# A change to a kernel

A Trainium2 kernel in raw Bass. Each change is traced through the code before it is run; then its result is given, and at the end why.

## The inputs

From the reference program:

~~~python
kernel_name = 'mk_adaln_ffn_d2_seqx_r8_da0e74'
~~~

The reference program's inputs, by name, type and shape:

~~~text
x: float32 [128, 32, 128]
fside_BxS_0: float32 [128, 32]
cond_1024: float32 [128, 128]
L0_ffn_gate_weight: float32 [8, 128]
L0_ffn_gate_bias: float32 [8]
L0_ffn_up_weights: float32 [8, 64, 128]
L0_ffn_down_weights: float32 [8, 128, 64]
L0_ffn_shared_up_weight: float32 [256, 128]
L0_ffn_shared_down_weight: float32 [128, 256]
L1_cond_Wz: float32 [256, 128]
L1_cond_bz: float32 [128]
L1_cond_Wr: float32 [256, 128]
L1_cond_br: float32 [128]
L1_cond_Wh: float32 [256, 128]
L1_cond_bh: float32 [128]
L1_cond_Wp: float32 [128, 128]
L1_cond_bp: float32 [128]
L1_ffn_ln1_w: float32 [128]
L1_ffn_ln1_b: float32 [128]
L1_ffn_w_qkv: float32 [128, 384]
L1_ffn_w_proj: float32 [128, 128]
L1_ffn_ln2_w: float32 [128]
L1_ffn_ln2_b: float32 [128]
L1_ffn_gate_w: float32 [128, 8]
L1_ffn_gate_b: float32 [8]
L1_ffn_w1: float32 [8, 128, 512]
L1_ffn_w2: float32 [8, 512, 128]
~~~

## The kernel

This version passes the check below. Parts that the changes do not touch are left out, as marked.

~~~python
import concourse.bass as bass
from concourse import mybir
from contextlib import ExitStack
F32 = mybir.dt.float32
BF16 = mybir.dt.bfloat16
I32 = mybir.dt.int32
ALU = mybir.AluOpType
ACT = mybir.ActivationFunctionType
AX = mybir.AxisListType
P = 128
B, N, D = 128, 32, 128
T = B * N
G = T // P
BG = P // N
MU, TOL, EPS, ITERS = 0.1, 1e-9, 1e-12, 31
class Memory:
    def __init__(self, nc, ctx):
        self.nc, self.ctx = nc, ctx
    def sb(self, name, shape, dt=F32):
        return self.ctx.enter_context(self.nc.sbuf_tensor(name, shape, dt))
    def ps(self, name, shape, dt=F32):
        return self.ctx.enter_context(self.nc.psum_tensor(name, shape, dt))
    def sem(self, name):
        return self.ctx.enter_context(self.nc.semaphore(name))
class Chain:
    def __init__(self, eng, sem, start=0):
        self.eng, self.sem, self.n = eng, sem, start
    def step(self, ins):
        ins.then_inc(self.sem, 1)
        self.n = self.n + 1
        self.eng.wait_ge(self.sem, self.n)
# ... lines 32 to 38 left out
TJ = 4
def sinkhorn(nc, io, consts, K, KT, u_last, v_last, early, x_n):
# ... lines 41 to 45 left out
    with ExitStack() as ctx:
        mem = Memory(nc, ctx)
# ... lines 48 to 69 left out
        over = mem.sb("over", [P, 2, G])
# ... lines 71 to 78 left out
        s = {n: mem.sem("s_" + n) for n in ("made", "clear", "x_in0", "x_in1", "x_in2", "x_in3", "xt_in0", "xt_in1",
# ... lines 80 to 82 left out
        per_half = {n: [mem.sem(f"s_{n}{h}") for h in range(HALVES)]
# ... lines 84 to 94 left out
        with nc.Block() as block:
            @block.sync
            def _(sp):
# ... lines 98 to 113 left out
                sp.dma_start(early.gate_b[:], io["gate_b0"].broadcast_to([P, 8])).then_inc(early.gate_in, 16)
            @block.gpsimd
            def _(pool):
                g = nc.gpsimd
                c = Chain(pool, s["made"])
                for t, width in ((same_batch, N), (own_batch, 1)):
                    v = t[:].rearrange("p (b n) -> p b n", n=width)
                    c.step(g.memset(t[:], 1.0))
                    c.step(g.affine_select(out=v, in_=v, compare_op=ALU.is_ge, fill=0.0, base=0,
                                           pattern=[[-N, BG], [0, width]], channel_multiplier=1))
                    c.step(g.affine_select(out=v, in_=v, compare_op=ALU.is_ge, fill=0.0, base=N - 1,
                                           pattern=[[N, BG], [0, width]], channel_multiplier=-1))
                c.step(g.memset(ones[:], 1.0))
                c.step(g.memset(pick[:], 0.0))
                c.step(g.affine_select(out=pick[:], in_=pick[:], compare_op=ALU.not_equal, fill=1.0, base=0,
                                       pattern=[[-32, TJ], [-1, 16]], channel_multiplier=1))
# ... lines 130 to 132 left out
                c.step(g.iota(rounds[:], pattern=[[1, ITERS]], base=0, channel_multiplier=0,
                              allow_small_or_imprecise_dtypes=True))
                c.step(g.memset(ident[:], 0.0))
                c.step(g.affine_select(out=ident[:], in_=ident[:], compare_op=ALU.not_equal, fill=1.0,
                                       base=0, pattern=[[-1, P]], channel_multiplier=1))
                g.iota(early.prefer[:], pattern=[[-1, 8]], base=8, channel_multiplier=0,
                       allow_small_or_imprecise_dtypes=True).then_inc(early.pref, 1)
                pool.sem_inc(s["u_read"], 1)
                with nc.gpsimd.Fori(0, ITERS) as i:
# ... lines 142 to 144 left out
                    g.tensor_tensor(u_diff[:], u_hist[:, i + 1, :], u_hist[:, i, :], ALU.subtract).then_inc(s["diffed"], 1)
# ... lines 146 to 150 left out
            def _(act):
                fn = nc.scalar.activation
                for c in range(LOADS):
                    act.wait_ge(x_in[c], 16)
                    fn(K[:, c * W:(c + 1) * W], K[:, c * W:(c + 1) * W], ACT.Exp, scale=-1.0 / MU).then_inc(s["k_exp"], 1)
                for c in range(LOADS):
                    act.wait_ge(xt_in[c], 16)
                    fn(KT[:, c * W:(c + 1) * W], KT[:, c * W:(c + 1) * W], ACT.Exp, scale=-1.0 / MU).then_inc(s["kt_exp"], 1)
                act.wait_ge(s["made"], 15)
                for h in range(HALVES):
                    act.sem_inc(v_kept[h], 1)
                with nc.scalar.Fori(0, ITERS) as i:
                    act.wait_ge(s["diffed"], i + 1)
                    fn(over[:, 0, :], u_diff[:], ACT.Abs).then_inc(s["u_read"], 1)
                    act.wait_ge(s["u_read"], i + 2)
                    fn(over[:, 1, :], over[:, 0, :], ACT.Relu, bias=neg_tol[:],
                       accum_out=moved[:, bass.ds(i, 1)]).then_inc(s["judged"], 1)
# ... lines 168 to 172 left out
            def _(pe):
                mm = nc.tensor.matmul
                pe.wait_ge(s["made"], 15)
# ... lines 176 to 209 left out
            def _(dve):
# ... lines 211 to 214 left out
                for n in range(LOADS):
                    dve.wait_ge(s["k_exp"], n + 1)
                    v.tensor_reduce(ksum[:, n * GL:(n + 1) * GL], Kv[:, n * GL:(n + 1) * GL, :], AX.X, ALU.add).then_inc(s["ksums"], 1)
                dve.wait_ge(s["made"], 15)
# ... lines 219 to 224 left out
                for h in range(HALVES):
                    gs = slice(h * HG, (h + 1) * HG)
                    tt(diagonal(h), first_u[:, gs].rearrange("p (j i) -> p j i", i=TI)[:, :, :, None].broadcast_to([P, TJ, TI, BG]),
                       own_batch[:, None, None, :].broadcast_to([P, TJ, TI, BG]), ALU.mult).then_inc(u_ready[h], 1)
                v.tensor_scalar(least[:], own_sum[:], EPS, None, ALU.mult).then_inc(s["dve"], 1)
                tt(r_sum[:], r_t[:], own_sum[:], ALU.mult).then_inc(s["dve"], 1)
                tt(r_blk[:], r_t[:, :, None].broadcast_to([P, G, BG]),
                   own_batch[:, None, :].broadcast_to([P, G, BG]), ALU.mult).then_inc(s["dve"], 1)
# ... lines 233 to 236 left out
                def scale_by_c(n):
                    dve.wait_ge(s["kt_exp"], n + 1)
                    here = KTv[:, n * BL:(n + 1) * BL, :]
                    tt(here, here, c_t[:, n * BL:(n + 1) * BL, None].broadcast_to([P, BL, N]), ALU.mult).then_inc(s["kt_scaled"], 1)
# ... lines 241 to 247 left out
                def rows(h, i, c):
# ... lines 249 to 256 left out
                base = c.n
# ... lines 258 to 291 left out
class EarlyWeights:
    def __init__(self, mem):
# ... lines 294 to 303 left out
        self.gru_in = mem.sem("gru_in")
        self.ffn_in = mem.sem("ffn_in")
        self.gate_in = mem.sem("gate_in")
        self.pref = mem.sem("pref")
class LateWeights:
    COUNT = 6
    def __init__(self, mem):
# ... lines 311 to 316 left out
        self.loaded = mem.sem("late_in")
class Schedule:
    J, JR, STEPS = 6, 4, 4
# ... lines 320 to 357 left out
    def count(self, groups):
        order = [p for group in groups for p in group]
        return {p: k + 1 for k, p in enumerate(order)}
def plan_ffn_gru(nc, io, consts, K, KT, u_last, v_last, pt_n, x_n, x1, ys, early, late, w1, w2, w_ready):
    ident = consts.ident
    E, GE = 8, 4
# ... lines 364 to 366 left out
    Z, R, C = range(3)
    S = Schedule()
    J, JR, STEPS, QS, PAIRS, ORDER = S.J, S.JR, S.STEPS, S.QS, S.PAIRS, S.ORDER
# ... lines 370 to 373 left out
    with ExitStack() as ctx:
        mem = Memory(nc, ctx)
# ... lines 376 to 407 left out
        scaled, t_mm, pt_ready, turned, l_mm, scored, dve_s, weighed, w_mm, w_even, w_odd, w_out, w_back0, w_back1 = (
            mem.sem("p_" + n) for n in ("scaled", "t_mm", "pt_ready", "turned", "l_mm", "scored", "dve", "weighed", "w_mm",
                                        "w_even", "w_odd", "w_out", "w_back0", "w_back1"))
        w_back = (w_back0, w_back1)
        h_mm, y_mm, relu_done, squared, gated, y_read = (
            mem.sem("f_" + n) for n in ("h_mm", "y_mm", "relu_done", "squared", "gated", "y_read"))
        gates_mm, c_mm, p_mm, r_done, z_done, c_done, h_done, rh_done, y_done, own = (
            mem.sem("g_" + n) for n in ("gates_mm", "c_mm", "p_mm", "r_done", "z_done", "c_done", "h_done", "rh_done",
                                        "y_done", "own"))
        with nc.Block() as block:
            @block.sync
            def _(sp):
# ... lines 420 to 430 left out
                sp.dma_start(cw_d[:, W:T], cw_t[:, W:T]).then_inc(w_out, 16)
# ... lines 432 to 442 left out
                sp.dma_start(late.gate_b[:], io["gate_b1"].broadcast_to([P, 8])).then_inc(late.loaded, 16)
# ... lines 444 to 539 left out
            def _(act):
                fn = nc.scalar.activation
                def rectify(p):
# ... lines 543 to 549 left out
                    fn(relu[:, p % S.RELUS, :], ps_h[p % 2][:], ACT.Relu).then_inc(relu_done, 1)
                def square(p):
# ... lines 552 to 554 left out
                    fn(act2[:, p % SLOTS_H, :], relu[:, p % S.RELUS, :], ACT.Square).then_inc(squared, 1)
# ... lines 556 to 566 left out
                fn(scores[:], ps_l, ACT.Sigmoid).then_inc(scored, 1)
# ... lines 568 to 575 left out
                for t in range(N):
                    q, k = divmod(t, STEPS)
                    act.wait_ge(gates_mm, t * 2 + 1)
                    fn(gate[:, R, :], ps_r[:, 0:B], ACT.Sigmoid, bias=bias[:, R:R + 1]).then_inc(r_done, 1)
                    act.wait_ge(gates_mm, t * 2 + 2)
                    fn(gate[:, Z, :], ps_z[:, 0:B], ACT.Sigmoid, bias=bias[:, Z:Z + 1]).then_inc(z_done, 1)
                    act.wait_ge(c_mm, t + 1)
                    fn(gate[:, C, :], ps_c[t % 2][:, 0:B], ACT.Tanh, bias=bias[:, C:C + 1]).then_inc(c_done, 1)
                    ops = S.act_at[t]
                    if k == STEPS - 1 and q < QS - 1:
                        ffn(ops[:1])
                        act.wait_ge(p_mm, q + 1)
                        fn(h_in[:], ps_p[:, 0:B], ACT.Tanh, bias=bias[:, 3:4]).then_inc(h_done, 1)
# ... lines 589 to 592 left out
            def _(dve):
# ... lines 594 to 613 left out
                for c in range(G // CH + 1):
                    if c < G // CH:
                        tt(Kv[:, c * CH:(c + 1) * CH, :], Kv[:, c * CH:(c + 1) * CH, :],
                           u_last[:, c * CH:(c + 1) * CH, None].broadcast_to([P, CH, D]), ALU.mult).then_inc(scaled, 1)
                    if c >= 1:
                        b = c - 1
                        dve.wait_ge(t_mm, b + 1)
                        tt(KT[:, b * W:(b + 1) * W].rearrange("p (b n) -> p b n", n=N),
                           ps_t[b % 2][:].rearrange("p (b n) -> p b n", n=N),
                           v_last[:, b * CB:(b + 1) * CB, None].broadcast_to([P, CB, N]), ALU.mult).then_inc(pt_ready, 1)
# ... lines 624 to 642 left out
                for n in range(2):
# ... lines 644 to 647 left out
                    c.step(tt(hot[:, n], eq[:], top[:, :, None].broadcast_to([P, G, E]), ALU.is_equal))
# ... lines 649 to 653 left out
                c.step(v.tensor_reduce(top[:], cw[:], AX.X, ALU.add))
                c.step(v.tensor_scalar(top[:], top[:], 1e-20, None, ALU.add))
                c.step(v.reciprocal(top[:], top[:]))
                v.scalar_tensor_tensor(out=cw[:], in0=cw[:], scalar=2.5, in1=top[:, :, None].broadcast_to([P, G, E]),
# ... lines 658 to 670 left out
                for t in range(N):
# ... lines 672 to 683 left out
                    c.step(tt(kept[:], h, zh[:], ALU.subtract))
# ... lines 685 to 691 left out
class NormStats:
# ... lines 693 to 699 left out
    def variance(self, v, c):
        s = self.six
        c.step(v.tensor_tensor(self.mean[:], s[:, :, 1], s[:, :, 4], ALU.add))
        c.step(v.tensor_tensor(self.a[:], s[:, :, 1], s[:, :, 4], ALU.subtract))
# ... lines 704 to 707 left out
        c.step(v.scalar_tensor_tensor(out=self.var[:], in0=self.var[:], scalar=1.0 / D, in1=self.a[:],
                                      op0=ALU.mult, op1=ALU.add))
# ... lines 710 to 718 left out
def norm_first(nc, io, consts, ys, x1, y_nat, xn_t, rows, late):
    ident = consts.ident
    with ExitStack() as ctx:
        mem = Memory(nc, ctx)
# ... lines 723 to 727 left out
        y_mm, y_out, r_mm, r_out, stats, own, rooted, xh_done, x_mm, x_out = (
            mem.sem("a_" + n) for n in ("y_mm", "y_out", "r_mm", "r_out", "stats", "own", "rooted", "xh_done", "x_mm", "x_out"))
        with nc.Block() as block:
            @block.tensor
            def _(pe):
# ... lines 733 to 738 left out
                for c in range(CHUNKS):
                    if c < 2:
                        pe.wait_ge(y_out, CHUNKS - 1 + c)
                    else:
                        pe.wait_ge(r_out, c - 1)
# ... lines 744 to 754 left out
            def _(act):
                with nc.scalar.Fori(0, CHUNKS // 2) as q:
                    for k in range(2):
                        act.wait_ge(y_mm, q * 2 + k + 1)
                        nc.scalar.copy(y_nat[:, bass.ds((q * 2 + k) * TC, TC), :],
                                       ps_n[k][:].rearrange("p (t d) -> p t d", d=D)).then_inc(y_out, 1)
                def residual(c):
                    act.wait_ge(r_mm, c + 1)
                    nc.scalar.copy(rows[:, c * TC:(c + 1) * TC, RESID:RESID + D],
                                   ps_n[c % 2][:].rearrange("p (t d) -> p t d", d=D)).then_inc(r_out, 1)
# ... lines 765 to 767 left out
                nc.scalar.activation(st.root[:], st.var[:], ACT.Sqrt).then_inc(rooted, 1)
# ... lines 769 to 771 left out
                with nc.scalar.Fori(0, CHUNKS // 2) as q:
                    for k in range(2):
                        act.wait_ge(x_mm, q * 2 + k + 1)
                        nc.scalar.activation(xn_t[:, :, bass.ds((q * 2 + k) * TC, TC)].rearrange("p b t -> p t b"),
# ... lines 776 to 778 left out
            def _(dve):
# ... lines 780 to 791 left out
                for t in range(N):
                    v.tensor_scalar(xh[:, t, :], y_nat[:, t, :], st.mean[:, t:t + 1], st.rstd[:, t:t + 1],
                                    ALU.subtract, ALU.mult).then_inc(xh_done, 1)
def attention(nc, io, consts, xn_t, o_t, late):
# ... lines 796 to 799 left out
    J, R, DK = 4, 4, 8
    CT = CB * N
    SCALE = 1.0 / float(DK) ** 0.5
    with ExitStack() as ctx:
        mem = Memory(nc, ctx)
# ... lines 805 to 811 stand in the diff
        most = mem.sb("most", [P, R, GR * J])
        total = mem.sb("total", [P, 2, GR * J * R])
        prob = mem.sb("prob", [P, 2, GR * J, R, N])
        prob_t = mem.sb("prob_t", [P, GR, J, P])
# ... lines 816 to 822 left out
        (masks, qkv_mm, s_mm, t_mm, o_mm, qk_out, v_out, t_out, o_out, max_done, sub_done, exp_done, sum_done,
         inv_done, norm_done, vb_clear, begun) = (mem.sem("t_" + n) for n in names)
        scores_view = ps_s[:, :, 0:CT].rearrange("p r (a k) -> p r a k", k=N)
        with nc.Block() as block:
            @block.gpsimd
            def _(pool):
# ... lines 829 to 832 left out
                c.step(g.affine_select(out=block_mask[:], in_=block_mask[:], compare_op=ALU.is_ge, fill=0.0, base=0,
                                       pattern=[[-DK, J], [-J * DK, R]], channel_multiplier=1))
                c.step(g.affine_select(out=block_mask[:], in_=block_mask[:], compare_op=ALU.is_ge, fill=0.0,
                                       base=DK - 1, pattern=[[DK, J], [J * DK, R]], channel_multiplier=-1))
                with nc.gpsimd.Fori(0, NC // 2) as i:
                    for k in range(2):
                        pool.wait_ge(inv_done, i * 2 + k + 1)
                        e = prob[:, k].rearrange("p a r n -> p (a r) n")
                        g.tensor_tensor(e, e, total[:, k, :, None].broadcast_to([P, GR * J * R, N]),
                                        ALU.mult).then_inc(norm_done, 1)
            @block.tensor
            def _(pe):
                mm = nc.tensor.matmul
                def project(c):
                    x = xn_t[:, bass.ds(c * CB, CB), :]
# ... lines 848 to 850 left out
                def scores(c):
# ... lines 852 to 854 left out
                    for n in range(CB * R):
                            g, q, r = n // 16, (n + n // 4) % 4, n % 4
                            b = g * BG + q
                            rows = slice(32 * r, 32 * r + 32)
                            last = mm(ps_s[32 * q:32 * q + 32, r, g * P:(g + 1) * P], qs[rows, b, :],
                                      km[rows, b].rearrange("p j n -> p (j n)"), start=True, stop=True)
# ... lines 861 to 898 left out
                turn(NC - 1, 1)
                mix(NC - 1, 1)
            @block.scalar
# ... lines 902 to 908 stand in the diff
                    act.wait_ge(qkv_mm, c + 1)
                    nc.scalar.copy(qs[:].rearrange("p b n -> p (b n)"), ps_qk[:, 0, :])
                    for j in range(J):
                        last = fn(km[:, :, j, :], ps_qk[:, 1, :].rearrange("p (b n) -> p b n", n=N), ACT.Copy,
                                  scale=head_mask[:, j:j + 1])
# ... lines 914 to 918 left out
                def output(c):
                    act.wait_ge(o_mm, c + 1)
                    nc.scalar.copy(o_t[:, :, bass.ds(c * CB, CB)].rearrange("p n b -> p b n"),
                                   ps_o[:, 0:CT].rearrange("p (b n) -> p b n", n=N)).then_inc(o_out, 1)
                def body(c, k, before, after):
                    act.wait_ge(sub_done, c + 2)
                    e = prob[:, k].rearrange("p a r n -> p (a r n)")
                    fn(e, e, ACT.Exp, scale=SCALE).then_inc(exp_done, 1)
# ... lines 927 to 934 left out
                body(1, 1, True, True)
                with nc.scalar.Fori(1, NC // 2 - 1) as i:
                    body(i * 2, 0, True, True)
# ... lines 938 to 943 stand in the diff
            def _(dve):
                v = nc.vector
                dve.wait_ge(masks, 3)
                v.tensor_reduce(head_mask[:], block_mask[:], AX.X, ALU.add).then_inc(masks, 1)
                dve.sem_inc(sub_done, 1)
                dve.wait_ge(vb_clear, 1)
                def place_v(c, k):
                    dve.wait_ge(qkv_mm, c + 1)
                    for r in range(R):
                        rows = slice(32 * r, 32 * r + 32)
                        last = v.transpose(vb[rows, k, :, :, r, :].rearrange("p b j d -> p (b j) d"),
                                           ps_v[rows, 0:CT].rearrange("p (a d) -> p a d", d=DK))
                    last.then_inc(v_out, 1)
                def body(c, k, before, after):
                    dve.wait_ge(s_mm, c + 1)
                    v.tensor_reduce(most[:], scores_view, AX.X, ALU.max).then_inc(max_done, 1)
# ... lines 960 to 962 left out
                    v.tensor_tensor(prob[:, k].rearrange("p a r n -> p r a n"), scores_view,
                                    most[:, :, :, None].broadcast_to([P, R, GR * J, N]), ALU.subtract).then_inc(sub_done, 1)
                    dve.wait_ge(exp_done, c + 1)
                    v.tensor_reduce(total[:, k], prob[:, k].rearrange("p a r n -> p (a r) n"), AX.X,
# ... lines 967 to 980 left out
                    body(i * 2 + 1, 1, True, True)
                body(NC - 2, 0, True, True)
                body(NC - 1, 1, True, False)
# ... lines 984 to 992 stand in the diff
PACK = 8
# ... lines 994 to 1005 stand in the diff
    E = E_MOE
    GT = 8
    GROUPS = N // GT
    GC = GT // TC
    w_proj, gate_w, gate_b, ln2_wb = late.w_proj, late.gate_w, late.gate_b, late.ln2_wb
    with ExitStack() as ctx:
        mem = Memory(nc, ctx)
        six = mem.sb("six2", [P, N, 6])
        total = mem.sb("total2", [P, N])
        gap = mem.sb("gap2", [P, N])
        var = mem.sb("var2", [P, N])
        root = mem.sb("root2", [P, N])
# ... lines 1018 to 1023 stand in the diff
        carry = mem.sb("carry", [P, GROUPS + 1, E])
        tile_no = mem.sb("tile_no", [P, TABLE])
        tile_at = mem.sb("tile_at", [P, TABLE])
        places = mem.sb("places", [P, TABLE // PACK, PACK])
        xn = mem.sb("xn2", [P, 2, TC * B])
        logits = mem.sb("logits1", [P, N, E])
        top = mem.sb("top1", [P, N])
        eq = mem.sb("eq1", [P, N, E])
# ... lines 1032 to 1037 stand in the diff
        past = mem.sb("past", [P, TABLE, E - 1])
# ... lines 1039 to 1044 stand in the diff
        ps_x = [mem.ps(f"ps_xt{k}", [P, TC * B]) for k in range(2)]
        ps_l = mem.ps("ps_lg", [P, N, E])
        ps_r = mem.ps("ps_rank", [P, GROUPS, GT + 1, E])
        names = ("made", "p_mm", "x2_done", "own", "summed", "rooted", "xh_done", "x_mm", "xn_out", "l_mm", "hot_done", "r_mm",
                 "slots_done", "row_ends", "carried")
        made, p_mm, x2_done, own, summed, rooted, xh_done, x_mm, xn_out, l_mm, hot_done, r_mm, slots_done, row_ends, carried = (
            mem.sem("r_" + n) for n in names)
        with nc.Block() as block:
            @block.gpsimd
            def _(pool):
                g = nc.gpsimd
                c = Chain(pool, made)
# ... lines 1057 to 1063 stand in the diff
                c.step(g.affine_select(out=before[:], in_=before[:], compare_op=ALU.is_ge, fill=0.0, base=-1,
                                       pattern=[[1, P]], channel_multiplier=-1))
                c.step(g.memset(rows[:, :, TOKEN + 1:ROW], 0.0))
                c.step(g.iota(rows[:, :, TOKEN].bitcast(I32), pattern=[[1, N]], base=0, channel_multiplier=N))
                c.step(g.memset(tables.nobody[:], 0.0))
# ... lines 1069 to 1075 stand in the diff
                for t in range(N):
                    if t % GT == 0:
                        pool.wait_ge(row_ends, t // GT + 1)
                        pool.wait_ge(slots_done, t // GT + 1)
                    pool.wait_ge(xh_done, t + 1)
                    g.indirect_dma_start(sorted_x, bass.IndirectOffsetOnAxis(ap=tables.slot_i[:, t:t + 1], axis=0),
                                         rows[:, t, :], None).then_inc(tables.sent, 16)
            @block.tensor
            def _(pe):
# ... lines 1085 to 1092 left out
                def turn(c):
# ... lines 1094 to 1096 left out
                    for k in range(TC):
                        last = nc.tensor.transpose(ps_x[c % 2][:, k * B:(k + 1) * B], rows[:, c * TC + k, 0:D], ident[:])
# ... lines 1099 to 1104 left out
                def rank(n):
                    pe.wait_ge(hot_done, n + 1)
                    if n == 0:
                        pe.wait_ge(made, 5)
                    pe.wait_ge(carried, n + 1)
                    here = ps_r[:, n]
                    mm(here, ident[:], carry[:, n, None, :].broadcast_to([P, GT + 1, E]), start=True, stop=False)
                    mm(here[:, 0:GT, :], before[:], hot[:, n * GT:(n + 1) * GT, :], start=False, stop=False)
                    for k in range(GT):
                        last = mm(here[:, k + 1:GT + 1, :], every[:], hot[:, n * GT + k, None, :].broadcast_to([P, GT - k, E]),
                                  start=False, stop=k == GT - 1)
                    last.then_inc(r_mm, 1)
                for n in range(GROUPS + 1):
                    for c in range(n * GC, (n + 1) * GC) if n < GROUPS else ():
# ... lines 1119 to 1126 left out
                rank(GROUPS - 1)
            @block.scalar
            def _(act):
                fn = nc.scalar.activation
                act.wait_ge(made, 1)
                for n in range(GROUPS):
                    gs = slice(n * GT, (n + 1) * GT)
                    act.wait_ge(summed, n + 1)
                    fn(root[:, gs], var[:, gs], ACT.Sqrt, bias=eps[:]).then_inc(rooted, 1)
                    act.wait_ge(row_ends, n + 1)
                    for t in range(n * GT, (n + 1) * GT):
                        fn(rows[:, t, 0:D], x2[:, t, :], ACT.Identity, scale=rstd[:, t:t + 1], bias=shift[:, t:t + 1]).then_inc(xh_done, 1)
                    for c in range(n * GC, (n + 1) * GC):
                        act.wait_ge(x_mm, c + 1)
# ... lines 1141 to 1146 stand in the diff
                tt, ts, stt = v.tensor_tensor, v.tensor_scalar, v.scalar_tensor_tensor
                c = Chain(dve, own)
                def add(n):
                    for q in range(n * GC, (n + 1) * GC):
# ... lines 1151 to 1158 left out
                def moments(n):
                    gs = slice(n * GT, (n + 1) * GT)
                    dve.wait_ge(own, c.n)
                    c.step(tt(gap[:, gs], six[:, gs, 1], six[:, gs, 4], ALU.subtract))
# ... lines 1163 to 1165 left out
                    c.step(stt(gap[:, gs], gap[:, gs], 0.25, gap[:, gs], ALU.mult, ALU.mult))
                    stt(var[:, gs], var[:, gs], 1.0 / D, gap[:, gs], ALU.mult, ALU.add).then_inc(summed, 1)
                def scales(n):
# ... lines 1169 to 1172 left out
                    c.step(stt(gap[:, gs], var[:, gs], LN_EPS, gap[:, gs], ALU.add, ALU.mult))
                    c.step(ts(gap[:, gs], gap[:, gs], -0.5, 1.5, ALU.mult, ALU.add))
                    c.step(tt(rstd[:, gs], rstd[:, gs], gap[:, gs], ALU.mult))
                    c.step(stt(rows[:, gs, RMS], var[:, gs], LN_EPS, rstd[:, gs], ALU.add, ALU.mult))
                    c.step(ts(rows[:, gs, MEAN], total[:, gs], 0.5, None, ALU.mult))
                    stt(shift[:, gs], total[:, gs], -0.5, rstd[:, gs], ALU.mult, ALU.mult).then_inc(row_ends, 1)
                def choose(n):
                    gs = slice(n * GT, (n + 1) * GT)
                    dve.wait_ge(l_mm, (n + 1) * GC)
                    if n == 0:
                        dve.wait_ge(made, 2)
                    c.step(tt(logits[:, gs, :], ps_l[:, gs, :], gate_b[:, None, :].broadcast_to([P, GT, E]), ALU.add))
                    c.step(v.tensor_reduce(top[:, gs], logits[:, gs, :], AX.X, ALU.max))
                    c.step(tt(eq[:, gs, :], logits[:, gs, :], top[:, gs, None].broadcast_to([P, GT, E]), ALU.is_equal))
                    c.step(tt(eq[:, gs, :], eq[:, gs, :], prefer[:, None, :].broadcast_to([P, GT, E]), ALU.mult))
                    c.step(v.tensor_reduce(top[:, gs], eq[:, gs, :], AX.X, ALU.max))
                    tt(hot[:, gs, :], eq[:, gs, :], top[:, gs, None].broadcast_to([P, GT, E]), ALU.is_equal).then_inc(hot_done, 1)
                def place(n):
                    gs = slice(n * GT, (n + 1) * GT)
                    dve.wait_ge(r_mm, n + 1)
# ... lines 1193 to 1199 stand in the diff
                add(0)
                moments(0)
                scales(0)
                for n in range(GROUPS):
                    if n + 1 < GROUPS:
                        add(n + 1)
                        moments(n + 1)
                        scales(n + 1)
                    choose(n)
                    place(n)
                dve.wait_ge(made, 11 + PACK)
                c.step(tt(count[:], carry[:, GROUPS, :], carry[:, 0, :], ALU.subtract))
                c.step(ts(tiles_i[:], count[:], float(P - 1), None, ALU.add))
                c.step(ts(tiles_i[:], tiles_i[:], P.bit_length() - 1, None, ALU.logical_shift_right))
                c.step(v.tensor_copy(tiles[:], tiles_i[:]))
                c.step(v.tensor_tensor_scan(out=tile_end[:], data0=ones[:, 0:E], data1=tiles[:], initial=0.0,
                                            op0=ALU.mult, op1=ALU.add))
# ... lines 1217 to 1240 stand in the diff
    E = E_MOE
    Q = HID // P
    BUFS = 8
    NEAR = 3
    out = io["out"].rearrange("b t d -> (b t) d")
    with ExitStack() as ctx:
        mem = Memory(nc, ctx)
        xt = mem.sb("xt", [P, BUFS, ROW])
        x_t = mem.sb("xT", [P, 2, P])
        w1_near = mem.sb("w1_near", [P, NEAR, HID])
        hid_t = mem.sb("hid_t", [P, 2, Q, P])
        resid = mem.sb("resid", [P, 2, D])
        yb = mem.sb("yb", [P, BUFS, D])
        ps_x = [mem.ps(f"m_x{k}", [P, 512]) for k in range(2)]
        ps_h = [mem.ps(f"m_h{k}", [P, HID]) for k in range(2)]
        ps_y = [mem.ps(f"m_y{k}", [P, 512]) for k in range(2)]
        loaded = [mem.sem(f"m_loaded{k}") for k in range(BUFS)]
        stored = [mem.sem(f"m_stored{k}") for k in range(BUFS)]
        x_mm, x_out, w_near, h_mm, h_out, y_mm, r_out, y_out = (
            mem.sem("m_" + n) for n in ("x_mm", "x_out", "w_near", "h_mm", "h_out", "y_mm", "r_out", "y_out"))
        def expert_of(words, d):
            return (words[d // PACK] >> (3 * (d % PACK))) & (E - 1)
        with nc.Block() as block:
# ... lines 1264 to 1273 stand in the diff
            @block.gpsimd
            def _(pool):
                for d in range(TILES):
                    k = d % BUFS
                    pool.wait_ge(y_out, d + 1)
                    nc.gpsimd.indirect_dma_start(out, bass.IndirectOffsetOnAxis(ap=xt[:, k, TOKEN:TOKEN + 1].bitcast(I32), axis=0),
                                                 yb[:, k, :], None, bounds_check=T - 1, oob_is_err=False).then_inc(stored[k], 16)
                for k in range(BUFS):
                    pool.wait_ge(stored[k], 16 * ((TILES - 1 - k) // BUFS + 1))
            @block.tensor
            def _(pe):
                mm = nc.tensor.matmul
                words = [pe.value_load(tables.packed_i[0:1, n:n + 1], min_val=0, max_val=E ** PACK - 1)
                         for n in range(TABLE // PACK)]
                def turn(d):
# ... lines 1289 to 1292 left out
                    nc.tensor.transpose(ps_x[d % 2][:, 0:P], xt[:, k, 0:P], ident[:]).then_inc(x_mm, 1)
# ... lines 1294 to 1302 left out
                def down(d):
                    at = expert_of(words, d) * HID
# ... lines 1305 to 1307 left out
                    for q in range(Q):
                        last = mm(ps_y[d % 2][:, 0:D], hid_t[:, d % 2, q, :], w2[:, bass.ds(at + q * D, D)],
# ... lines 1310 to 1314 left out
                for d in range(TILES):
                    if d + 2 < TILES:
                        turn(d + 2)
                    if d + 1 < TILES:
# ... lines 1319 to 1321 left out
            def _(act):
                fn = nc.scalar.activation
                def plain(d):
# ... lines 1325 to 1327 left out
                    fn(x_t[:, d % 2, :], ps_x[d % 2][:, 0:P], ACT.Identity, scale=ln2_wb[:, 0:1],
                       bias=ln2_wb[:, 1:2]).then_inc(x_out, 1)
                def curve(d):
# ... lines 1331 to 1333 left out
                    fn(hid_t[:, d % 2].rearrange("p q n -> p (q n)"), ps_h[d % 2][:], ACT.Gelu_apprx_tanh).then_inc(h_out, 1)
                plain(0)
                plain(1)
                for d in range(TILES):
                    curve(d)
                    if d + 2 < TILES:
                        plain(d + 2)
            @block.vector
            def _(dve):
                stt = nc.vector.scalar_tensor_tensor
                words = [dve.value_load(tables.packed_i[0:1, n:n + 1], min_val=0, max_val=E ** PACK - 1)
                         for n in range(TABLE // PACK)]
                def bring(d):
                    if d >= NEAR:
                        dve.wait_ge(h_mm, d - NEAR + 1)
                    nc.vector.tensor_copy(w1_near[:, d % NEAR, :],
                                          w1[:, bass.ds(expert_of(words, d) * HID, HID)]).then_inc(w_near, 1)
                def residual(d):
                    k = d % BUFS
                    dve.wait_ge(loaded[k], 16 * (d // BUFS + 1))
                    if d >= 2:
                        dve.wait_ge(y_out, d - 1)
                    stt(resid[:, d % 2, :], xt[:, k, 0:P], xt[:, k, RMS:RMS + 1], xt[:, k, RESID:RESID + D],
                        ALU.mult, ALU.add).then_inc(r_out, 1)
                dve.wait_ge(w_ready, 32)
                for d in range(NEAR - 1):
                    bring(d)
                residual(0)
                for d in range(TILES):
                    k = d % BUFS
                    if d + 1 < TILES:
                        residual(d + 1)
                    if d + NEAR - 1 < TILES:
                        bring(d + NEAR - 1)
                    dve.wait_ge(r_out, d + 1)
                    dve.wait_ge(y_mm, d + 1)
                    if d >= BUFS:
                        dve.wait_ge(stored[k], 16 * (d // BUFS))
                    stt(yb[:, k, :], ps_y[d % 2][:, 0:D], xt[:, k, MEAN:MEAN + 1], resid[:, d % 2, :],
                        ALU.add, ALU.add).then_inc(y_out, 1)
def adaln_ffn(nc, io):
    with ExitStack() as ctx:
        keep = Memory(nc, ctx)
        buf_a = keep.sb("buf_a", [P, T])
        buf_b = keep.sb("buf_b", [P, T])
        buf_x1 = keep.sb("x1", [P, N, B])
        buf_c = keep.sb("buf_c", [P, T])
        buf_d = keep.sb("buf_d", [P, T])
# ... lines 1382 to 1384 left out
        sorted_x = nc.dram_tensor("sorted_x", (SLOTS, ROW), F32, kind="Internal").ap()
        w_ready = keep.sem("w_ready")
        consts = Constants(keep)
        sinkhorn(nc, io, consts, buf_a, buf_b, u_last, v_last, early, buf_d)
        w1 = keep.sb("w1", [P, E_MOE * HID])
        w2 = keep.sb("w2", [P, E_MOE * HID])
# ... lines 1391 to 1395 left out
        rows = keep.sb("rows", [P, N, ROW])
        tables = Tables(keep)
        norm_first(nc, io, consts, ys, buf_x1, x2, xn_t, rows, late)
        attention(nc, io, consts, xn_t, o_t, late)
        project_and_route(nc, io, consts, o_t, x2, rows, late, tables, sorted_x)
        experts(nc, io, consts, late, tables, w1, w2, w_ready, sorted_x)
def kernel(**inputs):
# ... lines 1403 to 1407 left out
    x = a["x"].reshape(T, D)
    wz, wr, wh = (a[f"L1_cond_W{k}"] for k in "zrh")
    laid = {
        "x": x,
        "x_t": x.T,
        "x_nt": a["x"].transpose(2, 1, 0).reshape(D, T),
        "cond_t": a["cond_1024"].T,
        "r_t": a["fside_BxS_0"].reshape(G, P).T,
        "gate_w0_t": a["L0_ffn_gate_weight"].T,
        "gate_b0": a["L0_ffn_gate_bias"].reshape(1, -1),
        "up0_t": np.concatenate([a["L0_ffn_up_weights"].reshape(-1, D), a["L0_ffn_shared_up_weight"]]).T,
        "down0_t": np.concatenate([a["L0_ffn_down_weights"].transpose(0, 2, 1).reshape(-1, D),
                                   a["L0_ffn_shared_down_weight"].T]),
# ... lines 1421 to 1431 left out
        "w2": a["L1_ffn_w2"].reshape(E_MOE, HID // P, P, D).transpose(2, 0, 1, 3).reshape(P, -1),
# ... lines 1433 to 1438 left out
    return run(nc, [laid], core_ids=[0]).results[0]["out"]
~~~

## The check

Each version is built for the chip and then run in the instruction-level simulator with its race detector on. The run must end, and the outputs must be finite and agree with the reference within bounds. A version can fail by a data race, a semaphore race, a deadlock, NaN or inf, wrong values, a read of memory that it has not written, or a refusal by the build. The simulator fills memory that was never written with NaN and refuses most reads of bytes that still belong to an earlier tile.

## Change 1, to the kernel above

~~~diff
--- before.py
+++ after.py
@@ -805,7 +805,7 @@
         w_qkv = late.w_qkv
         block_mask = mem.sb("block_mask", [P, J, R])
         head_mask = mem.sb("head_mask", [P, J])
-        warm = mem.sb("warm", [P, 1])
+        warm = mem.sb("warm", [P, 2])
         qs = mem.sb("qs", [P, CB, N])
         km = mem.sb("km", [P, CB, J, N])
         vb = mem.sb("vb", [P, 2, CB, J, R, DK])
@@ -902,7 +902,7 @@
             def _(act):
                 fn = nc.scalar.activation
                 act.wait_ge(masks, 4)
-                fn(warm[:], head_mask[:, 0:1], ACT.Exp)
+                fn(warm[:, 0:1], head_mask[:, 0:1], ACT.Exp)
                 act.sem_inc(o_out, 1)
                 act.sem_inc(t_out, 2)
                 def heads_apart(c):
@@ -938,6 +938,7 @@
                     body(i * 2 + 1, 1, True, True)
                 body(NC - 2, 0, True, True)
                 body(NC - 1, 1, True, False)
+                fn(warm[:, 1:2], head_mask[:, 0:1], ACT.Sqrt)
                 turned(NC - 1)
                 output(NC - 1)
             @block.vector
@@ -984,9 +985,8 @@
 E_MOE, HID = 8, 4 * D
 TILES = T // P + E_MOE - 1
 TABLE = TILES + 1
-CAP = T + P
-NULL = E_MOE * CAP
-SLOTS = NULL + P
+CAP = P + T
+SLOTS = E_MOE * CAP
 ROW = 272
 RESID, RMS, MEAN, TOKEN = P, 2 * P, 2 * P + 1, 2 * P + 2
 NOBODY = 1 << 20
@@ -994,12 +994,10 @@
 class Tables:
     def __init__(self, mem):
         self.slot_i = mem.sb("slot_i", [P, N], I32)
-        self.fill_i = mem.sb("fill_i", [P, E_MOE], I32)
         self.base_i = mem.sb("base_i", [P, TABLE], I32)
         self.packed_i = mem.sb("packed_i", [P, TABLE // PACK], I32)
         self.nobody = mem.sb("nobody", [P, ROW])
         self.sent = mem.sem("sent")
-        self.fill_known = mem.sem("fill_known")
         self.filled = mem.sem("filled")
 def project_and_route(nc, io, consts, o_t, x2, rows, late, tables, sorted_x):
     ident, ones = consts.ident, consts.ones
@@ -1018,6 +1016,7 @@
         rstd = mem.sb("rstd2", [P, N])
         shift = mem.sb("shift2", [P, N])
         eps = mem.sb("eps2", [P, 1])
+        warm = mem.sb("warm2", [P, 1])
         prefer = mem.sb("prefer1", [P, E])
         before = mem.sb("before", [P, P], BF16)
         every = mem.sb("every", [P, P], BF16)
@@ -1032,6 +1031,7 @@
         hot = mem.sb("hot1", [P, N, E], BF16)
         slot = mem.sb("slot1", [P, N])
         count = mem.sb("count1", [P, E])
+        steps = mem.sb("steps1", [P, E - 1])
         tiles = mem.sb("tiles1", [P, E])
         tiles_i = mem.sb("tiles_i", [P, E], I32)
         tile_end = mem.sb("tile_end", [P, E])
@@ -1039,6 +1039,7 @@
         gone = mem.sb("gone", [P, TABLE, E - 1])
         expert = mem.sb("expert1", [P, TABLE])
         begun = mem.sb("begun1", [P, TABLE])
+        full = mem.sb("full1", [P, TABLE])
         real = mem.sb("real1", [P, TABLE])
         base = mem.sb("base1", [P, TABLE])
         ps_p = [mem.ps(f"ps_pr{k}", [P, TC * D]) for k in range(2)]
@@ -1057,7 +1058,7 @@
                 c.step(g.memset(eps[:], LN_EPS))
                 c.step(g.iota(prefer[:], pattern=[[-1, E]], base=E, channel_multiplier=0,
                               allow_small_or_imprecise_dtypes=True))
-                g.iota(carry[:, 0, :], pattern=[[CAP, E]], base=0, channel_multiplier=0,
+                g.iota(carry[:, 0, :], pattern=[[CAP, E]], base=P, channel_multiplier=0,
                        allow_small_or_imprecise_dtypes=True).then_inc(carried, 1)
                 c.step(g.memset(every[:], 1.0))
                 c.step(g.memset(before[:], 1.0))
@@ -1069,7 +1070,7 @@
                 c.step(g.memset(tables.nobody[:, TOKEN:TOKEN + 1].bitcast(I32), NOBODY))
                 c.step(g.iota(tile_no[:], pattern=[[1, TABLE]], base=0, channel_multiplier=0,
                               allow_small_or_imprecise_dtypes=True))
-                c.step(g.iota(tile_at[:], pattern=[[P, TABLE]], base=-NULL, channel_multiplier=0,
+                c.step(g.iota(tile_at[:], pattern=[[P, TABLE]], base=P, channel_multiplier=0,
                               allow_small_or_imprecise_dtypes=True))
                 for k in range(PACK):
                     c.step(g.memset(places[:, :, k], float(E ** k)))
@@ -1141,6 +1142,7 @@
                         if c >= 2:
                             act.wait_ge(l_mm, c - 1)
                         fn(xn[:, c % 2, :], ps_x[c % 2][:], ACT.Identity, scale=ln2_wb[:, 0:1], bias=ln2_wb[:, 1:2]).then_inc(xn_out, 1)
+                fn(warm[:], eps[:], ACT.Gelu_apprx_tanh)
             @block.vector
             def _(dve):
                 v = nc.vector
@@ -1193,7 +1195,6 @@
                     v.tensor_copy(carry[:, n + 1, :], ps_r[:, n, GT, :]).then_inc(carried, 1)
                     if n == GROUPS - 1:
                         dve.wait_ge(carried, GROUPS + 1)
-                        v.tensor_copy(tables.fill_i[:], carry[:, GROUPS, :]).then_inc(tables.fill_known, 1)
                     c.step(tt(eq[:, gs, :], ps_r[:, n, 0:GT, :], hot[:, gs, :], ALU.mult))
                     c.step(v.tensor_reduce(slot[:, gs], eq[:, gs, :], AX.X, ALU.add))
                     v.tensor_copy(tables.slot_i[:, gs], slot[:, gs]).then_inc(slots_done, 1)
@@ -1217,24 +1218,24 @@
                 c.step(tt(past[:], tile_end[:, None, 0:E - 1].broadcast_to([P, TABLE, E - 1]),
                           tile_no[:, :, None].broadcast_to([P, TABLE, E - 1]), ALU.is_le))
                 c.step(tt(gone[:], past[:], tiles[:, None, 0:E - 1].broadcast_to([P, TABLE, E - 1]), ALU.mult))
+                c.step(tt(steps[:], count[:, 1:E], count[:, 0:E - 1], ALU.subtract))
                 c.step(v.tensor_reduce(begun[:], gone[:], AX.X, ALU.add))
+                c.step(tt(gone[:], past[:], steps[:, None, :].broadcast_to([P, TABLE, E - 1]), ALU.mult))
+                c.step(v.tensor_reduce(full[:], gone[:], AX.X, ALU.add))
                 c.step(v.tensor_reduce(expert[:], past[:], AX.X, ALU.add))
                 c.step(ts(real[:], tile_no[:], tile_end[:, E - 1:E], None, ALU.is_lt))
                 c.step(stt(base[:], begun[:], -float(P), tile_at[:], ALU.mult, ALU.add))
+                c.step(stt(base[:], full[:], count[:, 0:1], base[:], ALU.add, ALU.min))
                 c.step(stt(base[:], expert[:], float(CAP), base[:], ALU.mult, ALU.add))
-                c.step(tt(base[:], base[:], real[:], ALU.mult))
-                c.step(ts(tables.base_i[:], base[:], float(NULL), None, ALU.add))
+                c.step(tt(tables.base_i[:], base[:], real[:], ALU.mult))
                 c.step(tt(places[:], places[:], expert[:].rearrange("p (w k) -> p w k", k=PACK), ALU.mult))
                 c.step(v.tensor_reduce(count[:, 0:TABLE // PACK], places[:], AX.X, ALU.add))
                 c.step(v.tensor_copy(tables.packed_i[:], count[:, 0:TABLE // PACK]))
             @block.sync
             def _(sp):
                 sp.wait_ge(made, 9)
-                sp.dma_start(sorted_x[NULL:SLOTS, :], tables.nobody[:]).then_inc(tables.filled, 16)
-                sp.wait_ge(tables.fill_known, 1)
-                for e in range(E):
-                    at = sp.value_load(tables.fill_i[0:1, e:e + 1], min_val=0, max_val=NULL - P)
-                    sp.dma_start(sorted_x[bass.ds(at, P), :], tables.nobody[:]).then_inc(tables.filled, 16)
+                sp.dma_start(sorted_x.rearrange("(e s) w -> s e w", s=CAP)[0:P],
+                             tables.nobody[:, None, :].broadcast_to([P, E, ROW])).then_inc(tables.filled, 16)
 def experts(nc, io, consts, late, tables, w1, w2, w_ready, sorted_x):
     ident = consts.ident
     ln2_wb = late.ln2_wb
@@ -1264,10 +1265,10 @@
             @block.sync
             def _(sp):
                 sp.wait_ge(tables.sent, 16 * N)
-                sp.wait_ge(tables.filled, 16 * (E + 1))
+                sp.wait_ge(tables.filled, 16)
                 for d in range(TILES):
                     k = d % BUFS
-                    at = sp.value_load(tables.base_i[0:1, d:d + 1], min_val=0, max_val=NULL)
+                    at = sp.value_load(tables.base_i[0:1, d:d + 1], min_val=0, max_val=SLOTS - P)
                     if d >= BUFS:
                         sp.wait_ge(stored[k], 16 * (d // BUFS))
                     sp.dma_start(xt[:, k, :], sorted_x[bass.ds(at, P), :]).then_inc(loaded[k], 16)
~~~

### Trace

1. Hunks in order.
- attention `warm` grows to [P, 2]; the Exp writes `warm[:, 0:1]`.
- A new ScalarE Sqrt writes `warm[:, 1:2]` from `head_mask[:, 0:1]`, with no semaphore.
- `CAP` stays 4224; `NULL` is removed; `SLOTS` = 8·4224 = 33792 rows.
- `fill_i` and `fill_known` are removed.
- New SBUF tensors: `warm2` [P,1], `steps1` [P,7], `full1` [P,TABLE].
- `carry[:, 0, :]` gets base P; `tile_at` gets base P.
- A new ScalarE Gelu writes `warm2` from `eps`.
- The `fill_i` copy goes; `dve.wait_ge(carried, GROUPS + 1)` stays.
- The `base_i` arithmetic is rewritten with `steps`, `full` and a min.
- The nobody fill becomes one broadcast DMA; `filled` gets 16.
- experts: waits `filled` ≥ 16, `max_val=SLOTS - P`.

2. Constants: T = 4096, TILES = 32+7 = 39, TABLE = 40, GROUPS = 4. Pool's `made` chain is unchanged: eps 1, prefer 2, every 3, before 4 and 5, rows memset 6, token iota 7, nobody 8 and 9, tile_no 10, tile_at 11, places 12 to 19. This agrees with `made, 9` and `made, 11 + PACK`.

3. Attention warm-ups. Do the two writes overlap? Exp writes column 0 and Sqrt column 1, so the bytes are disjoint. `head_mask` is written by VectorE with `.then_inc(masks, 1)`, and ScalarE passes `act.wait_ge(masks, 4)` at its start, long before the Sqrt. Its values are sums of a 0/1 mask, so Sqrt is finite. Nothing reads `warm`. The neighbours `turned(NC - 1)` and `output(NC - 1)` do not name `warm` in the printed lines; the body of `turned` is left out. The table load before an activation is placed by the compiler back end, as the Trainium skill, "ScalarE: Activation LUTs", states.

4. Gelu warm-up. `eps` is written at `made` 1 and ScalarE runs `act.wait_ge(made, 1)` first. `warm2` is its own tensor, written once and never read. The preceding instruction writes `xn`, a different tensor. It reads only `eps`, which no one rewrites.

5. Layout. Expert e now owns rows e·4224 to e·4224+127 as a nobody block, and tokens from e·4224+128. Slots are carry plus rank, so the largest is e·4224+128+4095 = (e+1)·4224−1, inside the region; for e = 7 this is 33791 < 33792. `count = carry[GROUPS] − carry[0]` is unaffected by the base.

6. Fill DMA against the scatter. The destination `rearrange("(e s) w -> s e w", s=CAP)[0:P]` has shape [128, 8, 272], names rows e·CAP+s for s < 128, each element once. The scatter writes rows from e·CAP+128 upward, so the two unordered writers are disjoint. The source `nobody[:, None, :]` keeps partitions in dim 0 with a step-0 middle dim; the Trainium skill, "DMA: Bandwidth & Descriptors", allows a source to repeat. Both sides are fp32, so no cast is needed on SP. The outer dim 128 gives 16 engines, 128·8/16 = 64 runs each of 1088 bytes, far below the descriptor limit. `nobody` is complete at `made` 9, which SP waits for.

7. Removed waits. `sp.wait_ge(tables.fill_known, 1)` guarded only the reads of `fill_i`, which are gone. The retained `dve.wait_ge(carried, GROUPS + 1)` still orders the copy into `carry[:, GROUPS, :]` before `count` reads it: 1 from the iota plus 4 copies gives 5. `filled` now has one DMA and one wait at the full 16, which passes only once all its data has landed.

8. New VectorE chain. Every added instruction is a `c.step`, so it completes before the next issues. `steps` reads `count`, written earlier in the chain. `begun` reads `gone` before the second `tt(gone...)` overwrites it, and `full` reads the new `gone` after a step. `stt(base, full, count[:, 0:1], base, add, min)` reads `count[:, 0:1]` before `tensor_reduce(count[:, 0:TABLE // PACK], ...)` overwrites it. All operands are SBUF starting at partition 0. `tt(tables.base_i, base, real, mult)` writes I32 from fp32 integers below 2^24, which the conversion keeps exact. The last step is still waited for on VectorE.

9. Meaning of `full`. `past[d, e]` is `tile_end[e] <= d`, monotone in e, so it is 1 for e < expert(d). The sum of `count[e+1] − count[e]` over those e is `count[expert] − count[0]`; adding `count[0]` gives `count[expert]`. With j = d − begun, base = expert·CAP + min(128·(j+1), count).

10. Trips by hand, expert with count 300, tiles 3. j = 0: min(128, 300) = 128, rows 128 to 255, tokens 0 to 127. j = 1: 256, tokens 128 to 255. j = 2: min(384, 300) = 300, rows 300 to 427, tokens 172 to 299. Count 50: base 50, rows 50 to 127 are nobody, 128 to 177 are tokens. Count 256, j = 1: base 256, exact. An empty expert has no tile, since equal `tile_end` values are skipped together. Tiles with `real` = 0 get base 0, expert 0's nobody block. Every row read is written, and no read passes row 127+count. The largest base is 7·4224+4096 = 33664 = SLOTS − P, matching `max_val`.

11. The overlap. In step 10, tokens 172 to 255 are loaded by tile j = 1 and again by tile j = 2. Reads may repeat. Do the stores? Each tile d issues `indirect_dma_start(out, ... xt[:, k, TOKEN] ..., yb[:, k, :]).then_inc(stored[k], 16)`, so those tokens' rows of `out` are written by store d and store d+1. Within one DMA indices stay unique, apart from NOBODY rows skipped by `bounds_check`.

12. Is store d+1 ordered after store d? Pool waits only `pool.wait_ge(y_out, d + 1)` before each issue. `y_out` for d+1 follows `dve.wait_ge(stored[k], 16 * (d // BUFS))` with k = (d+1) % 8, which covers store d−7, not store d. The load wait on SP covers the same older store. For d = 1: store 1 increments `stored[1]`, store 2 increments `stored[2]`, and no wait on `stored[1]` stands before store 2 issues. The Trainium skill, "DMA: Bandwidth & Descriptors", states that DMAs on the same engine or queue are not ordered and only the completion semaphore orders them. The passing version padded the last tile with nobody rows, so each row of `out` had one writer. Now two unordered DMA writes hit the same DRAM rows.

13. Does the case arise? 4096 tokens over 8 experts force some count ≥ 512. The overlap appears for any expert with count above 128 that is not a multiple of 128, which ordinary routing almost surely gives. Both writes carry the same token through the same expert's weights, so the values agree and the output would be right.

14. Weighing. The build, the bounds, the semaphore counts and the values all close. The one fault is the write-after-write on `out` between consecutive indirect stores, with no ordering wait on any schedule. The remaining doubt is how precisely the detector follows the rows of an indirect DMA: distinct scatters into `out` were already in flight together on disjoint rows, and now the rows coincide. The forecast is a data race on `out`, with a pass as the alternative.

Verdict before the run: it fails with a data race (chance of passing: 35 in 100).

### Result

The version failed with a data race.

~~~text
RaceCondition: Single-core race (core 0)
WRITE(out) without proper synchronization with prior op WRITE(out) that updates m_stored4 to 16, but this WRITE only waited on m_stored4 >= 0. Both are SDMA packets (numbered per (queue, engine) ring, over the whole run, in the order their producers registered them): prior is packet #36 on SWDGE queue 0 (qPoolDynamic) engine 11; current is packet #37 on SWDGE queue 0 (qPoolDynamic) engine 0: different SDMA engines of one queue, and nothing but a waited semaphore orders packets across engines. Remedy: wait the earlier DMA's semaphore before issuing the later one, or keep every packet of one des [cut]
Prior Instruction I-4871 :  PL DMACopy out=[dt.float32@out_set:[[128, 4096], [1, 128]]] in=[dt.float32@yb_set+512:[[1024, 128], [1, 128]], dt.int32@xt_set+1346:[[2176, 128], [1, 1]], R[Pool_val_4095_4869]] queue=qPoolDynamic mode=Copy oob_is_err=False cce_op=AluOpType.bypass single_packet=False ant_dge_precooked=False  update:S[m_stored4]+=16
Current Instruction I-4875 :  PL DMACopy out=[dt.float32@out_set:[[128, 4096], [1, 128]]] in=[dt.float32@yb_set+640:[[1024, 128], [1, 128]], dt.int32@xt_set+1618:[[2176, 128], [1, 1]], R[Pool_val_4095_4873]] queue=qPoolDynamic mode=Copy oob_is_err=False cce_op=AluOpType.bypass single_packet=False ant_dge_precooked=False  update:S[m_stored5]+=16
~~~

## Trying a fix

Step 12 found this fault: I-4871, updating `m_stored4`, is store 4 and I-4875, updating `m_stored5`, is store 5, on engines 11 and 0. Only adjacent tiles of one expert overlap, so a repair must make Pool wait for store d-1's full count before issuing store d.

~~~diff
--- before.py
+++ after.py
@@ -1278,4 +1278,6 @@
                     k = d % BUFS
                     pool.wait_ge(y_out, d + 1)
+                    if d:
+                        pool.wait_ge(stored[(d - 1) % BUFS], 16 * ((d - 1) // BUFS + 1))
                     nc.gpsimd.indirect_dma_start(out, bass.IndirectOffsetOnAxis(ap=xt[:, k, TOKEN:TOKEN + 1].bitcast(I32), axis=0),
                                                  yb[:, k, :], None, bounds_check=T - 1, oob_is_err=False).then_inc(stored[k], 16)
~~~

Before store d, Pool now waits until `stored[(d - 1) % BUFS]` holds all increments through store d-1, so every earlier store has landed. The next increment of that semaphore is store d+7, issued after this wait, so the count stays exact. Store d-1 needs nothing from store d, hence no deadlock. The remaining risk is a second fault that the first race hid, such as the early fill or the two-row-range arithmetic; steps 6 and 10 cover both. Chance of passing: 88 in 100.

The patched version passed the check.

The run confirms that waiting for the previous store's full count removes the race and that the early fill and row arithmetic hide no second one; the patched version was not run on a chip. The patch cures the fault but adds more order than needed: `if d:` makes each later store wait, also between full tiles or different experts, where no row repeats. It gives up having several stores in flight; the change's parts stay. The try's words "a repair must make Pool wait" were too strict: giving the repeated lanes an index that `bounds_check` skips would also leave one writer for each row.

## Why change 1 failed

Two DMAs that write the same rows of `out` need the first one known complete, for instance by a wait on its completion semaphore, before the second is issued. The repeat comes from `stt(base[:], full[:], count[:, 0:1], base[:], ALU.add, ALU.min)`, which slides an expert's last tile back over the one before it. Until this change nobody rows padded that tile, so each row of `out` had one writer.

By the code both writes carry the same `sorted_x` row through the same expert's weights, so on a chip either order likely leaves the right value (not run).

The trace in hindsight. Steps 11 and 12 decided it, and both hold. The first result settles step 14's doubt: the detector flagged two consecutive indirect stores, and the patched version, which orders them, passes. It also bears out step 13: the routing gives a count above 128 that is not a multiple of 128. The pass agrees with steps 6 and 10 on the fill and the bases. Step 13's claim of equal values was not tested on a chip. Step 3 rested on left-out lines: the first fill of `block_mask` and the body of `turned`.

To carry over. When a change clamps or slides tile windows so that they overlap, follow the repeated rows through to the scatter that stores them. Two DMAs writing one DRAM row need the first one known complete before the second is issued, for instance by a wait on its completion semaphore; masking out the repeated lanes also serves.
